# A change to a kernel

A Trainium2 kernel in raw Bass. Each change is traced through the code before it is run; then its result is given, and at the end why.

## The inputs

From the reference program:

~~~python
kernel_name = 'mk_vit_tower_d2_tok_img4096_r4_d197e6'
~~~

The reference program's inputs, by name, type and shape:

~~~text
x: float32 [32, 64, 64, 2]
L0_tok_A_abslog: float32 [64, 64]
L0_tok_A_phase: float32 [64, 64]
L0_attn_Wq: float32 [1024, 1024]
L0_attn_Wk: float32 [1024, 1024]
L0_attn_Wv: float32 [1024, 1024]
L0_attn_Wo: float32 [1024, 1024]
L0_ffn_w_idx: int32 [1024, 1024]
L0_ffn_absmax: float32 [16384]
L0_ffn_bias: float32 [1024]
L1_attn_W_in: float32 [4096, 1024]
L1_attn_conv_w: float32 [2048, 4]
L1_attn_conv_b: float32 [2048]
L1_attn_Wx: float32 [96, 2048]
L1_attn_dt_ln_w: float32 [64]
L1_attn_b_ln_w: float32 [16]
L1_attn_c_ln_w: float32 [16]
L1_attn_Wdt: float32 [2048, 64]
L1_attn_dt_bias: float32 [2048]
L1_attn_A: float32 [2048, 16]
L1_attn_D_param: float32 [2048]
L1_attn_W_out: float32 [1024, 2048]
L1_ffn_W_base: float32 [1024, 1024]
L1_ffn_b_base: float32 [1024]
L1_ffn_W_router: float32 [8, 1024]
L1_ffn_A: float32 [8, 16, 1024]
L1_ffn_B: float32 [8, 1024, 16]
~~~

## The kernel

This version passes the check below. Parts that the changes do not touch are left out, as marked.

~~~python
from contextlib import ExitStack
import numpy as np
import concourse.bass as bass
from concourse import mybir
F32 = mybir.dt.float32
F32R = mybir.dt.float32r
BF16 = mybir.dt.bfloat16
I32 = mybir.dt.int32
ALU = mybir.AluOpType
ACT = mybir.ActivationFunctionType
AXX = mybir.AxisListType.X
P = 128
NSEQ, S, E = 32, 64, 1024
NMODE = 64
KC = E // P
NB = 8
NBLK = NSEQ // NB
T = NB * S
DI = 2048
DC = DI // P
NST, RDT, TAPS = 16, 64, 4
PRM = RDT + 2 * NST
NEXP, RANK = 8, 16
LORA_SCALE = 2.0
PI = float(np.pi)
# ... lines 26 to 30 left out
RAW = 2
SPL = 4
AHEAD = 3
G = NST // 2
ND = P // NST
CCOL = {}
def constants():
    cols, at = [], 0
    def put(name, a):
        nonlocal at
        a = np.asarray(a, np.float32).reshape(P, -1)
        CCOL[name] = (at, a.shape[1])
        at += a.shape[1]
        cols.append(a)
# ... lines 45 to 51 left out
    ang = np.tile(np.repeat(ang, 2, axis=0), (2, 1))
# ... lines 53 to 68 left out
    put("t32", np.tile(np.arange(32), (P, 1)))
    put("t32x32", np.tile(32 * np.arange(32), (P, 1)))
# ... lines 71 to 75 left out
    put("tie", np.tile(np.tile(np.arange(NEXP, 0, -1), T // P), (P, 1)))
    return np.concatenate(cols, 1)
CONST_ARRAY = constants()
NCONST = CONST_ARRAY.shape[1]
TURN_HI, TURN_LO = 6.28125, 2 * PI - 6.28125
PI_IN = 3.1415925
LN_EXP = "natural_log_exp_and_others"
ROUND = 12582912.0
TAB_SIN, TAB_A, TAB_E, TAB_STEPS = [8, 16, 24, 32], 47, 49, 75
def bf16_parts(x):
    parts, rest = [], np.float32(x)
    for _ in range(3):
        bits = int(rest.view(np.uint32))
        top = np.uint32((bits + 0x7FFF + ((bits >> 16) & 1)) & 0xFFFF0000).view(np.float32)
        parts.append(float(top))
        rest = np.float32(rest - top)
    assert float(rest) == 0.0
    return parts
def code_parts(code):
    return [(n, p) for n, p in enumerate(bf16_parts(code)) if p != 0.0]
CODES = [(i, c) for i, c in enumerate(NF4) if c != 0.0]
MASKS = 6
HALF = KC * P // 2
def strip_use(i0, jj, n):
    return i0 // n + jj * (4 // n)
class Own:
    def __init__(self, eng, sem, start=0):
        self.eng, self.sem, self.start, self.n = eng, sem, start, 0
    def link(self, ins):
        self.n += 1
        ins.then_inc(self.sem, 1)
        self.eng.wait_ge(self.sem, self.start + self.n)
def tower(nc, ins, out, nblk=NBLK, stop=9):
    with ExitStack() as ctx:
        def sem(name):
            return ctx.enter_context(nc.semaphore(name))
        def sb(name, shape, dt=F32, c=ctx):
            return c.enter_context(nc.sbuf_tensor("sb_" + name, shape, dt))
        h0 = nc.dram_tensor("h_after_tok", [NBLK, P, KC, T], F32, kind="Internal").ap()
        w_ffn = nc.dram_tensor("w_ffn_dequantized", [KC, P, KC * P], F32, kind="Internal").ap()
        gates = nc.dram_tensor("gates", [NBLK, DC, P, T], F32, kind="Internal").ap()
        cst = sb("cst", [P, NCONST])
        wxT = sb("wxT", [P, DC, PRM])
        a_sb = sb("a_sb", [P, DC * NST])
        wr = sb("wr", [P, KC, NEXP])
        conv = sb("conv", [P, DC, TAPS + 3])
        bias = sb("bias", [P, KC, 2])
        lnw = sb("lnw", [P, 1])
        def C(name, a=0, n=None):
            c0, w = CCOL[name]
            return cst[:, c0 + a:c0 + (w if n is None else a + n)]
        with ExitStack() as c:
            hT = sb("hT", [P, KC, NSEQ, S], F32, c)
            coef = sb("coef", [P, S, NSEQ], F32, c)
            tab = sb("tab", [P, 4, S, 32], F32, c)
            xin = sb("xin", [P, 2, S, NSEQ], F32, c)
            etab = sb("etab", [P, 2, S, 32], F32, c)
            with ExitStack() as c2:
                wrk = sb("wrk", [P, 2, S, 32], F32, c2)
            dg = sb("dg", [P, len(CODES), 3, P], BF16, c)
            sb("over_wrk", [P, 1, 1024 + 128], F32, c)
# ... lines 137 to 175 left out
            sb("over_x", [P, 3 * KC, T], F32, c)
            gt = sb("gt", [P, 2, T], F32, c)
            wT = sb("wT", [P, T], F32, c)
            w16 = sb("w16", [P, T // P, P], F32, c)
            hwh = sb("hwh", [P, T], F32R, c)
            hwl = sb("hwl", [P, T], F32R, c)
        with ExitStack() as c:
            sb("over_bc", [P, 2 * NST, T], F32, c)
            xsh = sb("xsh", [P, T], F32R, c)
            xsl = sb("xsl", [P, T], F32R, c)
            pick = sb("pick", [P, 2, P], F32R, c)
        with ExitStack() as c:
            sb("under_bc", [P, 2 * NST - 6, T], F32, c)
            bc = sb("bc", [P, 2, T], F32, c)
            dA = sb("dA", [P, 2, 2, NB, S], F32, c)
            wst = sb("wst", [P, 4, 2, T], F32, c)
            dlt = sb("dlt", [P, 2, T], F32, c)
            du = sb("du", [P, 2, T], F32, c)
            gin = sb("gin", [P, 2, T], F32, c)
            spt = sb("spt", [P, 2, T], F32, c)
            wdt = sb("wdt", [RDT, 2, P], F32, c)
            dgD = sb("dgD", [P, 2, P], F32, c)
        with ExitStack() as c:
            yh = sb("yh", [P, DC, T], F32R, c)
            yl = sb("yl", [P, DC, T], F32R, c)
        psg = ctx.enter_context(nc.psum_tensor("psg", [P, 4, 512], F32))
        psx = ctx.enter_context(nc.psum_tensor("psx", [P, 4, 512], F32))
        s_cst = sem("s_cst")
        s_mode = sem("s_mode")
        s_x = sem("s_x")
# ... lines 206 to 226 left out
        s_act = sem("s_act")
        s_qk, s_perm, s_rot, s_logit = sem("s_qk"), sem("s_perm"), sem("s_rot"), sem("s_logit")
        s_ein, s_exp, s_prob, s_ptm, s_ptc = sem("s_ein"), sem("s_exp"), sem("s_prob"), sem("s_ptm"), sem("s_ptc")
        s_v, s_pv, s_ao, s_ah, s_al = sem("s_v"), sem("s_pv"), sem("s_ao"), sem("s_ah"), sem("s_al")
        s_conv, s_u, s_gt = sem("s_conv"), sem("s_u"), sem("s_gt")
        s_gst = [sem(f"s_gst{n}") for n in range(2)]
        s_gin = [sem(f"s_gin{n}") for n in range(2)]
        s_wdt = [sem(f"s_wdt{n}") for n in range(2)]
        s_prm, s_prms, s_prmA, s_xs = sem("s_prm"), sem("s_prms"), sem("s_prmA"), sem("s_xs")
        s_bcm, s_z = sem("s_bcm"), sem("s_z")
        s_bc = [sem("s_bc_b"), sem("s_bc_c")]
        s_dr, s_ur = sem("s_dr"), sem("s_ur")
        s_fx = sem("s_fx")
        s_settle = sem("s_settle")
        s_own = {n: sem(f"s_own_{n}") for n in ("norm", "soft", "conv", "prm", "sp", "y", "route")}
        s_dm, s_sp, s_sp1, s_sp2, s_dlt = sem("s_dm"), sem("s_sp"), sem("s_sp1"), sem("s_sp2"), sem("s_dlt")
        s_dA, s_w, s_scan, s_p, s_acc, s_y = sem("s_dA"), sem("s_w"), sem("s_scan"), sem("s_p"), sem("s_acc"), sem("s_y")
        s_xsh, s_xsl = sem("s_xsh"), sem("s_xsl")
        s_dgD = sem("s_dgD")
        s_yh, s_yl = sem("s_yh"), sem("s_yl")
        s_hs = sem("s_hs")
        s_rout, s_w16, s_wTm, s_wT, s_hw, s_hwh, s_hwl = (sem(n) for n in (
            "s_rout", "s_w16", "s_wTm", "s_wT", "s_hw", "s_hwh", "s_hwl"))
        s_rex = sem("s_rex")
        s_lora = sem("s_lora")
        CR_STRIP, CR_WL, CR_UPD, CR_CONV, CR_U, CR_GT = 1, 2, 4, 4, 2, 4
        CR_F, CR_MK = 2, 16
        CR_DM = 2
        CR_DLT, CR_SCAN, CR_ACC, CR_Y = 2, 2, 4, 2
        block = ctx.enter_context(nc.Block())
        LNU = 4 * KC
        def strip_done(b, i):
            return b * NSTRIP + i + 1 + CR_STRIP
        def settle(eng):
            eng.sem_inc(s_settle, 1)
        def loop(eng, n):
            settle(eng)
            return eng.Fori(0, n)
        def filter_tables_act(act):
            for t in range(4):
                act.wait_ge(s_tab, TAB_SIN[t])
                act.activation(tab[:, t, :, :], tab[:, t, :, :], ACT.Sin, bias=0.0).then_inc(s_tabA, 1)
            act.wait_ge(s_tab, TAB_A)
            act.activation(gco[:, 0:2, :], gco[:, 0:2, :], ACT.Sin).then_inc(s_tabA, 1)
            act.wait_ge(s_tab, TAB_E)
            act.activation(etab[:, :, :, :], etab[:, :, :, :], ACT.Exp).then_inc(s_tabA, 1)
            act.activation(gco[:, 2, :], mode[:, 0, :], ACT.Exp).then_inc(s_tabA, 1)
        @block.sync
        def _(sp):
            for dst, src in ((cst[:, :], ins["const"]), (wxT[:, :, :], ins["wx"]), (a_sb[:, :], ins["a"]),
                             (wr[:, :, :], ins["wr"]), (conv[:, :, :], ins["conv"]), (bias[:, :, :], ins["bias"]),
                             (lnw[0:PRM, :], ins["lnw"])):
                sp.dma_start(dst, src).then_inc(s_cst, 16)
            for r in (0, NMODE):
                sp.dma_start(mode[r:r + NMODE, 0, :], ins["abslog"]).then_inc(s_mode, 16)
# ... lines 282 to 285 left out
            def load_dq(m, q):
                sp.dma_start(dqi[:, q, :], ins["w_idx"][m, :, q * HALF:(q + 1) * HALF]).then_inc(s_dqi[q], 16)
                sp.dma_start(dqa[:, q, :], ins["absmax"][m, :, q * HALF:(q + 1) * HALF]).then_inc(s_dqi[q], 16)
            def store_dq(m, q):
                sp.wait_ge(s_dq, m * 2 + q + 1)
                sp.dma_start(w_ffn[m, :, q * HALF:(q + 1) * HALF], dqw[:, q, :]).then_inc(s_dqw[q], 16)
# ... lines 292 to 304 left out
            sp.wait_ge(s_h0, 16 * NBLK)
            def strips(b, i0, n4, src, s0):
                with loop(sp, n4) as jj:
                    for q in range(4):
                        i = i0 + q
                        sp.wait_ge(s_wl, b * NSTRIP + jj * 4 + (i - RAW) + 1 + CR_WL)
                        sp.dma_start(raw[:, i % RAW, :, :].rearrange("p k c -> p (k c)"), src[jj * 4 + (s0 + q)]
                                     ).then_inc(s_raw[i % RAW], 16)
# ... lines 313 to 330 left out
                    def load_gate(m, q):
                        sp.wait_ge(s_y, b * DC + m - 1 + CR_Y)
                        sp.dma_start(gin[:, q, :], gates[b, m]).then_inc(s_gin[q], 16)
# ... lines 334 to 357 left out
        def _(pool):
            pool.sem_inc(s_out, 16)
            pool.wait_ge(s_tab, TAB_A)
            for n, (_, code) in enumerate(CODES):
                for part, value in code_parts(code):
                    ins_ = pool.tensor_scalar(dg[:, n, part, :], C("ident"), value, None, ALU.mult)
            ins_.then_inc(s_dg, 1)
            pool.wait_ge(s_tab, TAB_STEPS)
            with pool.Fori(0, S // 2) as jj:
                for q in range(2):
                    f = jj * 2 + q
                    pool.wait_ge(s_px, f + 1)
                    pool.tensor_tensor(kmul[:, q, :, :].rearrange("p k (a b) -> p (k a) b", a=4),
                                       tab[:, 3, bass.ds(f, 1), :].rearrange("p o a -> p (o a)").unsqueeze(2).to_broadcast([P, 32, 32]),
                                       tab[:, 1, bass.ds(f, 1), :].to_broadcast([P, 32, 32]), ALU.mult).then_inc(s_py, 1)
            def split(b, i0, jj=0):
                i = b * NSTRIP + jj * 4 + i0
                pool.wait_ge(s_wh, i + 1)
                pool.tensor_tensor(wl[:, i0 % SPL, :, :], raw[:, i0 % RAW, :, :],
                                   wh[:, i0 % SPL, :, :].bitcast(F32), ALU.subtract).then_inc(s_wl, 1)
            def splits(b, i0, i1):
                for i in range(i0, i1):
                    split(b, i)
            def split_loop(b, i0, n4):
                with loop(pool, n4) as jj:
                    for q in range(4):
                        split(b, i0 + q, jj)
            pool.wait_ge(s_h0, 16 * NBLK)
            pool.sem_inc(s_wl, CR_WL)
            with pool.Fori(0, nblk) as b:
                if stop >= 2:
                    split_loop(b, QKV0, 6)
                    split_loop(b, WO0, 2)
                if stop >= 3:
                    split_loop(b, FFN0, 2)
                if stop >= 4:
                    split_loop(b, WIN0, 8)
                    splits(b, WOUT0, WOUT0 + AHEAD)
                    for q in range(2):
                        pool.wait_ge(s_bc[q], b + 1)
                    settle(pool)
                    pool.memset(dA[:, :, :, :, :].rearrange("p a n b s -> p (a n b s)"), 0.0).then_inc(s_z, 1)
                    with loop(pool, DC // 2) as jj:
                        for q in range(2):
                            for g in range(G):
                                pool.wait_ge(s_scan, b * DC * G + (jj * 2 + q) * G + g + 1 + CR_SCAN)
                                pool.tensor_tensor(wst[:, g % 4, :, :], wst[:, g % 4, :, :],
                                                   bc[:, 1:2, :].to_broadcast([P, 2, T]), ALU.mult).then_inc(s_p, 1)
                    splits(b, WOUT0 + AHEAD, WOUT0 + 4)
                    split_loop(b, WOUT0 + 4, 3)
                if stop >= 5:
                    splits(b, LA0, NSTRIP)
        @block.scalar
        def _(act):
            A = act.activation
            act.sem_inc(s_strip, CR_STRIP)
            act.wait_ge(s_mode, 32 * 2)
            act.wait_ge(s_cst, 16 * 7)
            filter_tables_act(act)
            with act.Fori(0, KC) as jj:
                for q in range(2):
                    act.wait_ge(s_dqi[q], jj * 32 + 32)
                    act.wait_ge(s_mk, jj * 30 + q * 15 + 1)
                    A(dqf[:, q, :], dqi[:, q, :], ACT.Copy).then_inc(s_dqf, 1)
                    for c in range(4):
                        f = jj * 8 + q * 4 + c
                        act.wait_ge(s_filt, f + 1 + CR_F)
                        A(hT[:, :, :, bass.ds(f, 1)].rearrange("p k c o -> p k (c o)"),
                          psg[:, c % 2, 0:KC * NSEQ].rearrange("p (k c) -> p k c", k=KC), ACT.Copy).then_inc(s_hT, 1)
            def split(b, i0, jj=0):
                act.wait_ge(s_raw[i0 % RAW], 16 * (b * (NSTRIP // RAW) + strip_use(i0, jj, RAW) + 1))
                if i0 < 4:
                    act.wait_ge(s_strip, b * NSTRIP + CR_STRIP)
                else:
                    act.wait_ge(s_strip, strip_done(b, jj * 4 + (i0 - SPL)))
                A(wh[:, i0 % SPL, :, :], raw[:, i0 % RAW, :, :], ACT.Copy).then_inc(s_wh, 1)
            def norm(b, L):
                for k in range(KC):
                    act.wait_ge(s_xc, b * LNU + L * KC + k + 1)
                    if k >= 2:
                        act.wait_ge(s_squ, b * LNU + L * KC + k - 1)
                    A(sq[:, k % 2, :], xc[:, k, :], ACT.Square).then_inc(s_sq, 1)
                act.wait_ge(s_squ, b * LNU + L * KC + KC)
                own = Own(act, s_act, b * U_ACT + min(L, 3) + L // 3)
                own.link(A(tA[:, :], psx[:, 1, :], ACT.Ln, bias=C("eps_ln")))
                A(tB[:, :], tA[:, :], ACT.Exp, scale=-0.5).then_inc(s_r0, 1)
                for k in range(KC):
                    act.wait_ge(s_xn, b * LNU + L * KC + k + 1)
                    A(xh[:, k, :], xc[:, k, :], ACT.Copy).then_inc(s_xh, 1)
            U_ACT = 4 + 1
            act.wait_ge(s_h0, 16 * NBLK)
            with act.Fori(0, nblk) as b:
                act.preload_act_table_set(LN_EXP)
                if stop >= 2:
                    for i in range(AHEAD):
                        split(b, i)
                    norm(b, 0)
                    for j in range(KC + 1):
                        if j >= 1:
                            act.wait_ge(s_ein, b * KC + j)
                            A(sm[:, :, :], sm[:, :, :], ACT.Exp, scale=0.125).then_inc(s_exp, 1)
                        if j < KC:
                            split(b, 3 * j + 3)
                        if j >= 1:
                            act.wait_ge(s_ptm, b * KC + j)
                            if j >= 2:
                                act.wait_ge(s_pv, b * KC + j - 1)
                            A(pT[:, :], psg[:, 3, :], ACT.Copy).then_inc(s_ptc, 1)
                        if j < KC:
                            split(b, 3 * j + 4)
                        if j >= 1:
                            act.wait_ge(s_ao, b * KC + j)
                            A(ah[:, j - 1, :], ao[:, :, :].rearrange("p b s -> p (b s)"), ACT.Copy).then_inc(s_ah, 1)
                        if j < KC:
                            split(b, 3 * j + 5)
                            act.wait_ge(s_strip, strip_done(b, 3 * j + 2))
                            if j >= 1:
                                act.wait_ge(s_pv, b * KC + j)
                            A(vf[:, :], psg[:, 2, :], ACT.Copy).then_inc(s_v, 1)
                    with loop(act, 2) as jj:
                        for q in range(4):
# ... lines 479 to 494 left out
                if stop >= 4:
                    norm(b, 2)
                    with loop(act, DC // 4) as jj:
                        for q in range(4):
# ... lines 499 to 501 left out
                            A(u[:, bass.ds(m, 1), :].rearrange("p o t -> p (o t)"),
                              cv[:, q % 2, :, :].rearrange("p b s -> p (b s)"), ACT.Silu,
                              bias=conv[:, bass.ds(m, 1), TAPS:TAPS + 1].rearrange("p o t -> p (o t)")).then_inc(s_u, 1)
                    with loop(act, DC // 4) as jj:
                        for q in range(4):
# ... lines 507 to 516 left out
                    act.wait_ge(s_prm, 2 * b + 1)
                    A(sq[0:PRM, 0, :], psx[0:PRM, 0, :], ACT.Square).then_inc(s_prms, 1)
                    act.wait_ge(s_prm, 2 * b + 2)
                    own = Own(act, s_act, b * U_ACT + 3)
                    own.link(A(tA[0:PRM, :], psx[0:PRM, 1, :], ACT.Ln, bias=C("eps_rms")[0:PRM, :]))
                    A(tB[0:PRM, :], tA[0:PRM, :], ACT.Exp, scale=-0.5).then_inc(s_prmA, 1)
                    act.wait_ge(s_xs, b + 1)
                    A(xsh[0:PRM, :], xs[0:PRM, :], ACT.Copy).then_inc(s_xsh, 1)
                    act.wait_ge(s_bcm, b * 2 + 2)
                    A(bc[:, 1, :], psg[:, 1, :], ACT.Copy).then_inc(s_bc[1], 1)
                    def soft1(m, q):
                        act.wait_ge(s_dm, b * DC + m + 1 + CR_DM)
                        A(spt[:, 0, :], psg[:, 3, :], ACT.Abs, bias=conv[:, bass.ds(m, 1), TAPS + 1:TAPS + 2].rearrange("p o t -> p (o t)")).then_inc(s_sp, 1)
                        act.wait_ge(s_sp, b * 2 * DC + 2 * m + 1)
                        A(spt[:, 0, :], spt[:, 0, :], ACT.Exp, scale=-1.0).then_inc(s_sp, 1)
                        A(dlt[:, q, :], psg[:, 3, :], ACT.Relu, bias=conv[:, bass.ds(m, 1), TAPS + 1:TAPS + 2].rearrange("p o t -> p (o t)"))
                    def soft2(m, q):
                        act.wait_ge(s_sp1, b * DC + m + 1)
                        A(spt[:, 1, :], spt[:, 1, :], ACT.Ln).then_inc(s_sp2, 1)
                    def diagonal(m, q):
                        act.wait_ge(s_y, b * DC + m - 1 + CR_Y)
                        A(dgD[:, q, :], C("ident"), ACT.Copy,
                          scale=conv[:, bass.ds(m, 1), TAPS + 2:TAPS + 3].rearrange("p o t -> p (o t)")).then_inc(s_dgD, 1)
                    def decay(m, q, g):
                        at = b * DC * G + m * G + g
                        act.wait_ge(s_dr, at + 1)
                        act.wait_ge(s_scan, at + 1)
                        for n in range(2):
                            ins_ = A(dA[:, g % 2, n, :, 1:S],
                                     psg[:, n, :].rearrange("p (b s) -> p b s", b=NB)[:, :, 1:S],
                                     ACT.Exp, scale=a_sb[:, bass.ds(m * NST + 2 * g + n, 1)])
                        ins_.then_inc(s_dA, 1)
                    def scan_step(m, q, more):
                        for g in range(G):
                            decay(m, q, g)
                            if more and g == 1:
                                soft1(m + 1, 1 - q)
                            if more and g == 3:
                                soft2(m + 1, 1 - q)
                            if more and g == 5:
                                diagonal(m + 1, 1 - q)
                    act.wait_ge(s_z, b + 1)
                    soft1(0, 0)
                    soft2(0, 0)
                    diagonal(0, 0)
                    with loop(act, DC // 2 - 1) as jj:
                        for q in range(2):
                            scan_step(jj * 2 + q, q, True)
                    scan_step(DC - 2, 0, True)
                    scan_step(DC - 1, 1, False)
                    act.wait_ge(s_y, (b + 1) * DC + CR_Y)
                    for m in range(DC):
                        A(yh[:, m, :], u[:, m, :], ACT.Copy).then_inc(s_yh, 1)
                    if stop >= 5:
                        with loop(act, 4) as jj:
                            for q in range(4):
                                split(b, WOUT0 + AHEAD + q, jj)
# ... lines 574 to 576 left out
                if stop >= 5:
# ... lines 578 to 581 left out
                    act.wait_ge(s_wTm, b + 1)
                    A(wT[:, :], psx[:, 1, :], ACT.Copy).then_inc(s_wT, 1)
                    act.wait_ge(s_hw, b + 1)
                    A(hwh[:, :], wT[:, :], ACT.Copy).then_inc(s_hwh, 1)
                    for i in range(BASE0 + 2, NSTRIP):
                        split(b, i)
        @block.tensor
        def _(pe):
# ... lines 590 to 592 left out
            with pe.Fori(0, KC) as jj:
                for q in range(2):
                    for c in range(4):
# ... lines 596 to 609 left out
                        ins_.then_inc(s_filt, 1)
            def strip(b, i0, jj, bank, X, Xl, start=True, stop_=True, k0=0):
                pe.wait_ge(s_wl, b * NSTRIP + jj * 4 + i0 + 1 + CR_WL)
                s_ = i0 % SPL
                n = 0
                for w_, x_ in ((wh, X), (wl, X), (wh, Xl)):
                    for k in range(KC):
                        ins_ = mm(psg[:, bank, :], w_[:, s_, k, :], x_[:, k0 + k, :],
                                  start=start and n == 0, stop=stop_ and n == 3 * KC - 1)
                        n += 1
                return ins_.then_inc(s_strip, 1)
            def normed(b, L):
                return (lambda k: pe.wait_ge(s_xh, b * LNU + L * KC + k + 1),
                        lambda k: pe.wait_ge(s_xl, b * LNU + L * KC + k + 1))
            def strip_pair(b, i0, jj, banks, X, Xl, ready, one_chunk=False):
                for s in range(2):
                    pe.wait_ge(s_wl, b * NSTRIP + jj * 4 + i0 + s + 1 + CR_WL)
# ... lines 627 to 641 left out
            def norm(b, L):
                if L == 0:
                    pe.wait_ge(s_h, 16 * b + 16)
                    for k in range(KC):
                        ins_ = mm(psx[:, 0, :], C("mean"), h[:, k, :], start=(k == 0), stop=(k == KC - 1))
                else:
                    pe.wait_ge(s_hs, (3 * b + L) * (KC + 1))
                    ins_ = mm(psx[:, 0, :], C("mean"), hs[:, :], start=True, stop=True)
                ins_.then_inc(s_mean, 1)
                for k in range(KC):
                    pe.wait_ge(s_sq, b * LNU + L * KC + k + 1)
                    mm(psx[:, 1, :], C("mean"), sq[:, k % 2, :], start=(k == 0), stop=(k == KC - 1)).then_inc(s_squ, 1)
            def upd(b, n):
                pe.wait_ge(s_upd, b * 40 + n + CR_UPD)
            def out_loop(b, i0, p, X, Xl, ready=None):
                with loop(pe, 2) as jj:
                    for q in range(4):
                        if ready and q < 2:
                            if q == 0:
                                upd(b, 8 * p + jj * 4 + 1 - 3)
                                strip_pair(b, i0, jj, (0, 1), X, Xl, ready)
                            continue
                        upd(b, 8 * p + jj * 4 + q - 3)
                        strip(b, i0 + q, jj, q, X, Xl)
            with pe.Fori(0, nblk) as b:
                if stop >= 2:
                    norm(b, 0)
                    for j in range(KC + 1):
# ... lines 670 to 697 left out
                        if j < KC:
                            if j >= 1:
                                pe.wait_ge(s_rot, b * 16 + 2 * j)
                            for t, (src, off) in enumerate(((qs, 1), (ks, 2))):
                                pe.wait_ge(s_qk, b * 16 + 2 * j + off)
                                mm(psx[:, t, :], C("swap"), src[:, :], start=True, stop=True).then_inc(s_perm, 1)
                            if j >= 1:
                                pe.wait_ge(s_v, b * KC + j)
# ... lines 706 to 731 left out
                if stop >= 4:
# ... lines 733 to 748 left out
                    pe.wait_ge(s_prms, b + 1)
                    mm(psx[0:PRM, 1, :], C("rms", 0, PRM)[0:PRM, :], sq[0:PRM, 0, :], start=True, stop=True).then_inc(s_prm, 1)
                    pe.wait_ge(s_xsl, b + 1)
                    pe.wait_ge(s_gt, (b + 1) * DC + CR_GT)
                    for q in range(2):
                        pe.wait_ge(s_gst[q], (b + 1) * 16 * (DC // 2) + 16)
                    for i in range(2):
                        mm(psg[:, i, :], pick[0:PRM, i, :], xsh[0:PRM, :], start=True, stop=False)
                        mm(psg[:, i, :], pick[0:PRM, i, :], xsl[0:PRM, :], start=False, stop=True).then_inc(s_bcm, 1)
                    def delta(m, half, q):
                        pe.wait_ge(s_dlt, b * DC + m + CR_DLT)
                        pe.wait_ge(s_wdt[q], 16 * (b * (DC // 2) + half + 1))
                        mm(psg[:, 3, :], wdt[:, q, :], xs[0:RDT, :], start=True, stop=True).then_inc(s_dm, 1)
                    def spread_of(dst, src, g, n):
                        r0 = 32 * ((2 * g + n) % 4)
                        v0 = CCOL["spread"][0] + (g // 2) * P
                        return mm(dst, cst[r0:r0 + 32, v0:v0 + P], src[r0:r0 + 32, :], start=True, stop=True)
                    def spreads(rate, drive):
                        if rate is not None:
                            m, q, g = rate
                            pe.wait_ge(s_dlt, b * DC + m + 1 + CR_DLT)
                            pe.wait_ge(s_dA, b * DC * G + m * G + g)
                        if drive is not None:
                            m, q, g = drive
                            pe.wait_ge(s_scan, b * DC * G + m * G + g + 1)
                        if rate is not None:
                            m, q, g = rate
                            spread_of(psg[:, 0, :], dlt[:, q, :], g, 0)
                            spread_of(psg[:, 1, :], dlt[:, q, :], g, 1).then_inc(s_dr, 1)
                        if drive is not None:
                            m, q, g = drive
                            spread_of(psx[:, 2 * (g % 2), :], du[:, q, :], g, 0)
                            spread_of(psx[:, 2 * (g % 2) + 1, :], du[:, q, :], g, 1).then_inc(s_ur, 1)
                    def sums(m, q, g):
                        if g == 0:
                            pe.wait_ge(s_y, b * DC + m + CR_Y)
                            pe.wait_ge(s_dgD, b * DC + m + 1)
                            mm(psg[:, 2, :], dgD[:, q, :], u[:, bass.ds(m, 1), :].rearrange("p o t -> p (o t)"), start=True, stop=False)
                        pe.wait_ge(s_p, b * DC * G + m * G + g + 1)
                        for n in range(2):
                            i = (2 * g + n) % 4
                            v0 = CCOL["gather"][0] + (g // 2) * 32
                            ins_ = mm(psg[32 * i:32 * i + 32, 2, :], cst[:, v0:v0 + 32], wst[:, g % 4, n, :],
                                      start=False, stop=(g >= G - 2))
                        ins_.then_inc(s_acc, 1)
                    def channels(m, half, q, first, last):
                        for g in range(G):
                            if g < G - 1:
                                spreads((m, q, g + 1), (m, q, g))
                            else:
                                spreads(None if last else (m + 1, 1 - q, 0), (m, q, g))
                            if g == 0 and not last:
                                delta(m + 1, half + q, 1 - q)
                            if g >= 3:
                                sums(m, q, g - 3)
                            elif not first:
                                sums(m - 1, 1 - q, g + G - 3)
# ... lines 806 to 816 left out
                    with loop(pe, 4) as jj:
                        for q in range(2):
                            upd(b, 16 + jj * 2 + q - 1)
                            if q == 0:
                                strip_pair(b, WOUT0, jj, (0, 0), yh, yl,
                                           (lambda k: pe.wait_ge(s_yh, b * DC + k + 1),
                                            lambda k: pe.wait_ge(s_yl, b * DC + k + 1)), one_chunk=True)
                            else:
                                strip(b, WOUT0 + 2, jj, q, yh, yl, True, False)
                                strip(b, WOUT0 + 3, jj, q, yh, yl, False, True, KC)
                if stop >= 5:
# ... lines 828 to 849 left out
                    for m in range(KC):
                        if m >= 4:
                            upd(b, 24 + m - 3)
                        for n, (w_, x_) in enumerate(((wh, hwh), (wl, hwh), (wh, hwl))):
                            ins_ = mm(psg[:, (m + 1) % 4, :], w_[:, LB0 % SPL, m, :], x_[:, :], start=(n == 0), stop=(n == 2))
                        ins_.then_inc(s_lora if m < KC - 1 else s_strip, 1)
                    upd(b, 32)
                    settle(pe)
                    out_loop(b, BASE0, 4, xh, xl)
        @block.vector
        def _(v):
# ... lines 861 to 882 left out
            ph = mode[:, 1, :]
            def reduce_turns(dst, ang, tmp, cols):
                own.link(ts(tmp, ang, 1.0 / (2 * PI), C("phase", cols, 1), ALU.mult, ALU.add))
                own.link(ts(tmp, tmp, ROUND, None, ALU.add))
                own.link(ts(tmp, tmp, ROUND, None, ALU.subtract))
                own.link(stt(dst, tmp, -TURN_HI, ang, ALU.mult, ALU.add))
                own.link(stt(dst, tmp, -TURN_LO, dst, ALU.mult, ALU.add))
                own.link(ts(dst, dst, C("phase_rad", cols, 1), None, ALU.add))
                own.link(ts(dst, dst, PI_IN, -PI_IN, ALU.min, ALU.max))
# ... lines 892 to 967 left out
            def newton(own, var, eps, r0, tmp):
                own.link(stt(tmp, var, eps, r0, ALU.add, ALU.mult))
                own.link(tt(tmp, tmp, r0, ALU.mult))
                own.link(ts(tmp, tmp, -0.5, 1.5, ALU.mult, ALU.add))
                own.link(tt(r0, r0, tmp, ALU.mult))
            def norm(b, L):
                v.wait_ge(s_mean, 4 * b + L + 1)
                for k in range(KC):
                    tt(xc[:, k, :], h[:, k, :], psx[:, 0, :], ALU.subtract).then_inc(s_xc, 1)
                v.wait_ge(s_r0, 4 * b + L + 1)
                newton(Own(v, s_own["norm"], b * 16 + L * 4), psx[:, 1, :], C("eps_ln"), tB[:, :], tA[:, :])
                for k in range(KC):
                    tt(xc[:, k, :], xc[:, k, :], tB[:, :], ALU.mult).then_inc(s_xn, 1)
                for k in range(KC):
                    v.wait_ge(s_xn, b * LNU + L * KC + k + 1)
                    v.wait_ge(s_xh, b * LNU + L * KC + k + 1)
                    tt(xl[:, k, :], xc[:, k, :], xh[:, k, :].bitcast(F32), ALU.subtract).then_inc(s_xl, 1)
            def hk(m):
                return h[:, bass.ds(m, 1), :].rearrange("p o t -> p (o t)")
            def start_sum(b, L):
                settle(v)
                v.memset(hs[:, :], 0.0).then_inc(s_hs, 1)
            def add_to_sum(b, L, m):
                v.wait_ge(s_upd, b * 40 + (L - 1) * 8 + m + 1 + CR_UPD)
                v.wait_ge(s_hs, (3 * b + L - 1) * (KC + 1) + m + 1)
                tt(hs[:, :], hs[:, :], hk(m), ALU.add).then_inc(s_hs, 1)
# ... lines 994 to 1007 left out
            def over_b(name, lo=0, hi=P):
                return C(name)[lo:hi, :].unsqueeze(1).to_broadcast([hi - lo, NB, S])
            with v.Fori(0, nblk) as b:
                if stop >= 2:
                    v.wait_ge(s_h, 16 * b + 16)
                    norm(b, 0)
                    for j in range(KC + 1):
                        if j >= 1:
# ... lines 1016 to 1025 left out
                            tt(sm[:, :, :], sm[:, :, :], smx[:, 0, :].unsqueeze(2).to_broadcast([P, NB, S]),
                               ALU.subtract).then_inc(s_ein, 1)
                            v.wait_ge(s_exp, b * KC + j)
                            own.link(v.tensor_reduce(smx[:, 1, :], sm[:, :, :], AXX, ALU.add))
# ... lines 1030 to 1049 left out
                        if j < KC:
                            for t, xcos in enumerate((qc, kc)):
                                v.wait_ge(s_qk, b * 16 + 2 * j + 1 + t)
                                v.wait_ge(s_perm, b * 16 + 2 * j + 1 + t)
                                tt(xcos[:, :], xcos[:, :], psx[:, t, :], ALU.add).then_inc(s_rot, 1)
                        if j >= 1:
                            v.wait_ge(s_ah, b * KC + j)
                            v.wait_ge(s_ao, b * KC + j)
                            tt(al[:, j - 1, :], ao[:, :, :].rearrange("p b s -> p (b s)"), ah[:, j - 1, :].bitcast(F32),
                               ALU.subtract).then_inc(s_al, 1)
                    add_loop(b, WO0, None, 1)
                if stop >= 3:
# ... lines 1062 to 1064 left out
                if stop >= 4:
# ... lines 1066 to 1073 left out
                            def tap(k):
                                return conv[:, bass.ds(m, 1), k:k + 1].rearrange("p o t -> p (o t)")
# ... lines 1076 to 1085 left out
                    newton(own, psx[0:PRM, 1, :], C("eps_rms")[0:PRM, :], tB[0:PRM, :], tA[0:PRM, :])
                    stt(xs[0:PRM, :], psx[0:PRM, 0, :], lnw[0:PRM, :], tB[0:PRM, :], ALU.mult, ALU.mult).then_inc(s_xs, 1)
                    v.wait_ge(s_xsh, b + 1)
                    tt(xsl[0:PRM, :], xs[0:PRM, :], xsh[0:PRM, :].bitcast(F32), ALU.subtract).then_inc(s_xsl, 1)
                    v.wait_ge(s_bcm, b * 2 + 1)
                    v.tensor_copy(bc[:, 0, :], psg[:, 0, :]).then_inc(s_bc[0], 1)
                    v.wait_ge(s_bc[0], b + 1)
                    v.wait_ge(s_bc[1], b + 1)
                    def um(m):
                        return u[:, bass.ds(m, 1), :].rearrange("p o t -> p (o t)")
                    def softplus1(m):
                        own = Own(v, s_own["sp"], b * 3 * DC + m * 3)
                        v.wait_ge(s_sp, b * 2 * DC + m * 2 + 2)
                        own.link(ts(spt[:, 1, :], spt[:, 0, :], 1.0, None, ALU.add))
                        stt(spt[:, 0, :], spt[:, 1, :], 1.0, spt[:, 0, :], ALU.subtract, ALU.subtract).then_inc(s_sp1, 1)
                    def softplus2(m, q):
                        own = Own(v, s_own["sp"], b * 3 * DC + m * 3 + 1)
                        v.wait_ge(s_sp2, b * DC + m + 1)
                        own.link(tt(spt[:, 1, :], spt[:, 1, :], spt[:, 0, :], ALU.subtract))
                        own.link(tt(dlt[:, q, :], dlt[:, q, :], spt[:, 1, :], ALU.add))
                        tt(du[:, q, :], dlt[:, q, :], um(m), ALU.mult).then_inc(s_dlt, 1)
                    def gated(m, q, half):
                        v.wait_ge(s_acc, b * DC * G + m * G + G + CR_ACC)
                        v.wait_ge(s_gin[q], 16 * (b * (DC // 2) + half + 1))
                        tt(um(m), psg[:, 2, :], gin[:, q, :], ALU.mult).then_inc(s_y, 1)
                    def drive(m, g):
                        v.wait_ge(s_ur, b * DC * G + m * G + g + 1)
                        x = psx[:, 2 * (g % 2):2 * (g % 2) + 2, :]
                        tt(x, x, bc[:, 0:1, :].to_broadcast([P, 2, T]), ALU.mult).then_inc(s_w, 1)
                    def scan_step(m, q, half, first, last):
                        for g in range(G):
                            at = b * DC * G + m * G + g
                            if g < G - 1:
                                drive(m, g + 1)
                            elif not last:
                                drive(m + 1, 0)
                            v.wait_ge(s_dA, at + 1)
                            v.wait_ge(s_w, at + 1)
                            v.wait_ge(s_acc, at + 1)
                            v.tensor_tensor_scan(wst[:, g % 4, :, :].rearrange("p n t -> p (n t)"),
                                                 dA[:, g % 2, :, :, :].rearrange("p n b s -> p (n b s)"),
                                                 psx[:, 2 * (g % 2):2 * (g % 2) + 2, :].rearrange("p n t -> p (n t)"), 0.0,
                                                 ALU.mult, ALU.add).then_inc(s_scan, 1)
                            if g == 2 and not first:
                                gated(m - 1, 1 - q, half - 1 if q == 0 else half)
                            if g == 2 and not last:
                                softplus1(m + 1)
                            if g == 5 and not last:
                                softplus2(m + 1, 1 - q)
                    softplus1(0)
                    softplus2(0, 0)
                    drive(0, 0)
                    scan_step(0, 0, 0, True, False)
                    with loop(v, DC // 2 - 1) as jj:
                        scan_step(jj * 2 + 1, 1, jj, False, False)
                        scan_step(jj * 2 + 2, 0, jj + 1, False, False)
                    scan_step(DC - 1, 1, DC // 2 - 1, False, True)
                    gated(DC - 1, 1, DC // 2 - 1)
                    for m in range(DC):
                        v.wait_ge(s_yh, b * DC + m + 1)
                        tt(yl[:, m, :], u[:, m, :], yh[:, m, :].bitcast(F32), ALU.subtract).then_inc(s_yl, 1)
                    start_sum(b, 3)
                    with loop(v, 4) as jj:
# ... lines 1149 to 1153 left out
                if stop >= 5:
# ... lines 1155 to 1157 left out
                    def by_e(a):
                        return a.rearrange("p (t e) -> p t e", e=NEXP)
                    def spread(a):
                        return a.unsqueeze(2).to_broadcast([P, T // P, NEXP])
                    lg, o1, o2, l2 = (rt[:, n, :] for n in range(4))
# ... lines 1163 to 1166 left out
                    for x, top, one in ((lg, m1, o1), (l2, m2, o2)):
# ... lines 1168 to 1172 left out
                        if x is lg:
                            own.link(stt(l2, o1, -3e38, lg, ALU.mult, ALU.add))
                    tt(ex, m2, m1, ALU.subtract).then_inc(s_rex, 1)
                    v.wait_ge(s_rex, 2 * b + 2)
                    own.link(ts(r1, ex, 1.0, None, ALU.add))
# ... lines 1178 to 1184 left out
                    v.tensor_copy(w16[:, :, :].rearrange("p t (e r) -> p t e r", r=RANK),
                                  by_e(o1).unsqueeze(3).to_broadcast([P, T // P, NEXP, RANK])).then_inc(s_w16, 1)
                    v.wait_ge(s_wT, b + 1)
                    v.wait_ge(s_strip, strip_done(b, LA0))
                    tt(wT[:, :], wT[:, :], psg[:, 0, :], ALU.mult).then_inc(s_hw, 1)
                    v.wait_ge(s_hw, b + 1)
                    v.wait_ge(s_hwh, b + 1)
                    tt(hwl[:, :], wT[:, :], hwh[:, :].bitcast(F32), ALU.subtract).then_inc(s_hwl, 1)
                    for m in range(KC):
                        if m < KC - 1:
# ... lines 1195 to 1201 left out
def strips_of(wT):
    i, o = wT.shape
    a = wT.reshape(i // (KC * P), KC, P, o // P, P).transpose(3, 0, 2, 1, 4)
    return a.reshape(o // P, i // (KC * P), P, KC * P)
# ... lines 1206 to 1214 left out
    conv = np.concatenate([n["L1_attn_conv_w"], n["L1_attn_conv_b"][:, None], n["L1_attn_dt_bias"][:, None],
                           n["L1_attn_D_param"][:, None]], 1)
# ... lines 1217 to 1231 left out
def kernel(**inputs):
# ... lines 1233 to 1236 left out
    for name, a in laid_out(inputs).items():
        a = np.ascontiguousarray(a)
        arrays[f"in_{name}"] = a
        aps[name] = nc.dram_tensor(f"in_{name}", a.shape, mybir.dt.from_np(a.dtype), kind="ExternalInput").ap()
    out = nc.dram_tensor("out_0", (NBLK, P, KC, T), F32, kind="ExternalOutput").ap()
# ... lines 1242 to 1246 left out
~~~

## The check

Each version is built for the chip and then run in the instruction-level simulator with its race detector on. The run must end, and the outputs must be finite and agree with the reference within bounds. A version can fail by a data race, a semaphore race, a deadlock, NaN or inf, wrong values, a read of memory that it has not written, or a refusal by the build. The simulator fills memory that was never written with NaN and refuses most reads of bytes that still belong to an earlier tile.

## Change 1, to the kernel above

~~~diff
--- before.py
+++ after.py
@@ -121,6 +121,7 @@
         conv = sb("conv", [P, DC, TAPS + 3])
         bias = sb("bias", [P, KC, 2])
         lnw = sb("lnw", [P, 1])
+        spread = sb("spread", [P, 4, P], F32R)
         def C(name, a=0, n=None):
             c0, w = CCOL[name]
             return cst[:, c0 + a:c0 + (w if n is None else a + n)]
@@ -185,12 +186,16 @@
             xsl = sb("xsl", [P, T], F32R, c)
             pick = sb("pick", [P, 2, P], F32R, c)
         with ExitStack() as c:
-            sb("under_bc", [P, 2 * NST - 6, T], F32, c)
+            sb("under_bc", [P, 2 * NST - 12, T], F32, c)
             bc = sb("bc", [P, 2, T], F32, c)
             dA = sb("dA", [P, 2, 2, NB, S], F32, c)
             wst = sb("wst", [P, 4, 2, T], F32, c)
-            dlt = sb("dlt", [P, 2, T], F32, c)
-            du = sb("du", [P, 2, T], F32, c)
+            dlt = sb("dlt", [P, T], F32, c)
+            du = sb("du", [P, T], F32, c)
+            rate_h = sb("rate_h", [P, 2, T], F32R, c)
+            rate_l = sb("rate_l", [P, 2, T], F32R, c)
+            drive_h = sb("drive_h", [P, 2, T], F32R, c)
+            drive_l = sb("drive_l", [P, 2, T], F32R, c)
             gin = sb("gin", [P, 2, T], F32, c)
             spt = sb("spt", [P, 2, T], F32, c)
             wdt = sb("wdt", [RDT, 2, P], F32, c)
@@ -236,6 +241,7 @@
         s_bcm, s_z = sem("s_bcm"), sem("s_z")
         s_bc = [sem("s_bc_b"), sem("s_bc_c")]
         s_dr, s_ur = sem("s_dr"), sem("s_ur")
+        s_hi, s_lo = sem("s_hi"), sem("s_lo")
         s_fx = sem("s_fx")
         s_settle = sem("s_settle")
         s_own = {n: sem(f"s_own_{n}") for n in ("norm", "soft", "conv", "prm", "sp", "y", "route")}
@@ -397,12 +403,23 @@
                         pool.wait_ge(s_bc[q], b + 1)
                     settle(pool)
                     pool.memset(dA[:, :, :, :, :].rearrange("p a n b s -> p (a n b s)"), 0.0).then_inc(s_z, 1)
-                    with loop(pool, DC // 2) as jj:
+                    def low_parts(m, q):
+                        pool.wait_ge(s_hi, b * DC + m + 1)
+                        pool.tensor_tensor(rate_l[:, q, :], dlt[:, :], rate_h[:, q, :].bitcast(F32), ALU.subtract)
+                        pool.tensor_tensor(drive_l[:, q, :], du[:, :], drive_h[:, q, :].bitcast(F32), ALU.subtract).then_inc(s_lo, 1)
+                    def products(m, q, last):
+                        for g in range(G):
+                            if g == 4 and not last:
+                                low_parts(m + 1, 1 - q)
+                            pool.wait_ge(s_scan, b * DC * G + m * G + g + 1 + CR_SCAN)
+                            pool.tensor_tensor(wst[:, g % 4, :, :], wst[:, g % 4, :, :],
+                                               bc[:, 1:2, :].to_broadcast([P, 2, T]), ALU.mult).then_inc(s_p, 1)
+                    low_parts(0, 0)
+                    with loop(pool, DC // 2 - 1) as jj:
                         for q in range(2):
-                            for g in range(G):
-                                pool.wait_ge(s_scan, b * DC * G + (jj * 2 + q) * G + g + 1 + CR_SCAN)
-                                pool.tensor_tensor(wst[:, g % 4, :, :], wst[:, g % 4, :, :],
-                                                   bc[:, 1:2, :].to_broadcast([P, 2, T]), ALU.mult).then_inc(s_p, 1)
+                            products(jj * 2 + q, q, False)
+                    products(DC - 2, 0, False)
+                    products(DC - 1, 1, True)
                     splits(b, WOUT0 + AHEAD, WOUT0 + 4)
                     split_loop(b, WOUT0 + 4, 3)
                 if stop >= 5:
@@ -446,6 +463,7 @@
                     A(xh[:, k, :], xc[:, k, :], ACT.Copy).then_inc(s_xh, 1)
             U_ACT = 4 + 1
             act.wait_ge(s_h0, 16 * NBLK)
+            A(spread[:, :, :], C("spread").rearrange("p (v c) -> p v c", v=4), ACT.Copy)
             with act.Fori(0, nblk) as b:
                 act.preload_act_table_set(LN_EXP)
                 if stop >= 2:
@@ -529,10 +547,14 @@
                         A(spt[:, 0, :], psg[:, 3, :], ACT.Abs, bias=conv[:, bass.ds(m, 1), TAPS + 1:TAPS + 2].rearrange("p o t -> p (o t)")).then_inc(s_sp, 1)
                         act.wait_ge(s_sp, b * 2 * DC + 2 * m + 1)
                         A(spt[:, 0, :], spt[:, 0, :], ACT.Exp, scale=-1.0).then_inc(s_sp, 1)
-                        A(dlt[:, q, :], psg[:, 3, :], ACT.Relu, bias=conv[:, bass.ds(m, 1), TAPS + 1:TAPS + 2].rearrange("p o t -> p (o t)"))
+                        A(dlt[:, :], psg[:, 3, :], ACT.Relu, bias=conv[:, bass.ds(m, 1), TAPS + 1:TAPS + 2].rearrange("p o t -> p (o t)"))
                     def soft2(m, q):
                         act.wait_ge(s_sp1, b * DC + m + 1)
                         A(spt[:, 1, :], spt[:, 1, :], ACT.Ln).then_inc(s_sp2, 1)
+                    def high_parts(m, q):
+                        act.wait_ge(s_dlt, b * DC + m + 1 + CR_DLT)
+                        A(rate_h[:, q, :], dlt[:, :], ACT.Copy)
+                        A(drive_h[:, q, :], du[:, :], ACT.Copy).then_inc(s_hi, 1)
                     def diagonal(m, q):
                         act.wait_ge(s_y, b * DC + m - 1 + CR_Y)
                         A(dgD[:, q, :], C("ident"), ACT.Copy,
@@ -554,10 +576,13 @@
                             if more and g == 3:
                                 soft2(m + 1, 1 - q)
                             if more and g == 5:
+                                high_parts(m + 1, 1 - q)
+                            if more and g == 5:
                                 diagonal(m + 1, 1 - q)
                     act.wait_ge(s_z, b + 1)
                     soft1(0, 0)
                     soft2(0, 0)
+                    high_parts(0, 0)
                     diagonal(0, 0)
                     with loop(act, DC // 2 - 1) as jj:
                         for q in range(2):
@@ -759,26 +784,32 @@
                         pe.wait_ge(s_dlt, b * DC + m + CR_DLT)
                         pe.wait_ge(s_wdt[q], 16 * (b * (DC // 2) + half + 1))
                         mm(psg[:, 3, :], wdt[:, q, :], xs[0:RDT, :], start=True, stop=True).then_inc(s_dm, 1)
-                    def spread_of(dst, src, g, n):
+                    def spread_of(dst, src, g, n, high):
                         r0 = 32 * ((2 * g + n) % 4)
-                        v0 = CCOL["spread"][0] + (g // 2) * P
-                        return mm(dst, cst[r0:r0 + 32, v0:v0 + P], src[r0:r0 + 32, :], start=True, stop=True)
+                        return mm(dst, spread[r0:r0 + 32, g // 2, :], src[r0:r0 + 32, :], start=high, stop=not high)
                     def spreads(rate, drive):
                         if rate is not None:
                             m, q, g = rate
-                            pe.wait_ge(s_dlt, b * DC + m + 1 + CR_DLT)
+                            pe.wait_ge(s_lo, b * DC + m + 1)
                             pe.wait_ge(s_dA, b * DC * G + m * G + g)
                         if drive is not None:
                             m, q, g = drive
                             pe.wait_ge(s_scan, b * DC * G + m * G + g + 1)
-                        if rate is not None:
-                            m, q, g = rate
-                            spread_of(psg[:, 0, :], dlt[:, q, :], g, 0)
-                            spread_of(psg[:, 1, :], dlt[:, q, :], g, 1).then_inc(s_dr, 1)
-                        if drive is not None:
-                            m, q, g = drive
-                            spread_of(psx[:, 2 * (g % 2), :], du[:, q, :], g, 0)
-                            spread_of(psx[:, 2 * (g % 2) + 1, :], du[:, q, :], g, 1).then_inc(s_ur, 1)
+                        for high in (True, False):
+                            if rate is not None:
+                                m, q, g = rate
+                                x = rate_h if high else rate_l
+                                spread_of(psg[:, 0, :], x[:, q, :], g, 0, high)
+                                rated = spread_of(psg[:, 1, :], x[:, q, :], g, 1, high)
+                                if not high:
+                                    rated.then_inc(s_dr, 1)
+                            if drive is not None:
+                                m, q, g = drive
+                                x = drive_h if high else drive_l
+                                spread_of(psx[:, 2 * (g % 2), :], x[:, q, :], g, 0, high)
+                                driven = spread_of(psx[:, 2 * (g % 2) + 1, :], x[:, q, :], g, 1, high)
+                                if not high:
+                                    driven.then_inc(s_ur, 1)
                     def sums(m, q, g):
                         if g == 0:
                             pe.wait_ge(s_y, b * DC + m + CR_Y)
@@ -1102,8 +1133,8 @@
                         own = Own(v, s_own["sp"], b * 3 * DC + m * 3 + 1)
                         v.wait_ge(s_sp2, b * DC + m + 1)
                         own.link(tt(spt[:, 1, :], spt[:, 1, :], spt[:, 0, :], ALU.subtract))
-                        own.link(tt(dlt[:, q, :], dlt[:, q, :], spt[:, 1, :], ALU.add))
-                        tt(du[:, q, :], dlt[:, q, :], um(m), ALU.mult).then_inc(s_dlt, 1)
+                        own.link(tt(dlt[:, :], dlt[:, :], spt[:, 1, :], ALU.add))
+                        tt(du[:, :], dlt[:, :], um(m), ALU.mult).then_inc(s_dlt, 1)
                     def gated(m, q, half):
                         v.wait_ge(s_acc, b * DC * G + m * G + G + CR_ACC)
                         v.wait_ge(s_gin[q], 16 * (b * (DC // 2) + half + 1))
@@ -1130,7 +1161,7 @@
                                 gated(m - 1, 1 - q, half - 1 if q == 0 else half)
                             if g == 2 and not last:
                                 softplus1(m + 1)
-                            if g == 5 and not last:
+                            if g == 4 and not last:
                                 softplus2(m + 1, 1 - q)
                     softplus1(0)
                     softplus2(0, 0)
~~~

### Trace

1. Hunks in order.
 - `spread`, [P, 4, P] F32R, becomes a persistent SBUF buffer of 2,048 bytes per partition.
 - The scan overlay changes. `under_bc` goes from 26 to 20 rows of 2,048 bytes. `dlt` and `du` become single buffers. `rate_h`, `rate_l`, `drive_h` and `drive_l` are added, each [P, 2, T] F32R.
 - Semaphores `s_hi` and `s_lo` are added.
 - Pool: `low_parts`, `products`, and a peeled loop.
 - ACT: one copy into `spread`, `dlt` without a slot, and `high_parts` in the prologue and at g == 5.
 - PE: each spread becomes a high and a low F32R matmul, gated by `s_lo`.
 - Vector: `softplus2` writes single `dlt`/`du` and moves from g == 5 to g == 4.

2. Overlay in bytes from the context base.
 - Old: bc 53248, dA 57344, wst 65536, dlt 81920, du 86016, gin 90112.
 - New: bc 40960, dA 45056, wst 53248, dlt 69632, du 71680, rate_h 73728, rate_l 77824, drive_h 81920, drive_l 86016, gin 90112.
 - The terms -12288 - 4096 + 16384 cancel, so gin, spt, wdt and dgD keep their offsets. Only `spread` adds 2 KiB overall. The total cannot be formed because lines 137 to 175 are left out.

3. Does a moved buffer land on live data, taking the sibling contexts to share this base?
 - `gt` follows `over_x` (24 × 2048 = 49152), so it covers 49152 to 53248. The new `dA[:, 1]` lies exactly there.
 - Pool's memset of dA could therefore overtake the DMA that stores gates. Pool waits `s_bc[q]` at b + 1. Both bc copies wait on `s_bcm`, and PE issues those matmuls only after `pe.wait_ge(s_gst[q], (b + 1) * 16 * (DC // 2) + 16)`. The stores have landed.
 - bc and the first half of dA cover the end of the 24 rows that `over_x` skips. PE finishes the WIN strips before the bcm matmuls, and MATMULs complete in program order by the Trainium skill's TensorE page, so `s_bcm` closes these reads.
 - Which buffers those rows hold is left out, and so is the place of `xs`.

4. `xsh` (65536), `xsl` (67584) and `pick` (69632 to 70656).
 - The new wst slot 3 covers xsh and xsl, and dlt covers pick. The first write into dlt is the Relu of `soft1(0, 0)` on ACT.
 - ACT has already passed `act.wait_ge(s_bcm, b * 2 + 2)`, so PE's reads of pick and xsh/xsl are over. wst slot 3 is first written at scan (0,3), later still.
 - The old wst slot 1 already covered pick, so pick cannot survive a block in either version. Its writer is not printed.

5. `yl`, 32768 to 65536, now covers bc, dA and wst slots 0 to 2.
 - Vector writes yl after `gated(DC - 1, ...)`, which waits for all `s_acc`. That implies PE's last reads of wst and Pool's last product, which is also the last read of bc. `yh` ends at 32768, below bc.

6. Is `spread` written before it is read?
 - ACT copies it once, after `s_cst` and `s_h0`, without an increment. The chain to PE is: a later ACT copy raises `s_hi`, Pool waits and raises `s_lo`, PE waits `s_lo`. ACT's queue is strict FIFO.
 - The Vector block's `def spread(a)` is local to that function, so PE's `spread_of` sees the buffer. The width is four P-wide columns, as the old index `(g // 2) * P` used.

7. Single `dlt`: can the Relu of channel m+1 overwrite channel m while Pool still reads it?
 - At g == 0 of channel m, PE runs `spreads((m,q,1),(m,q,0))`, which waits `s_lo >= b*DC + m + 1`, and only then `delta(m + 1, ...)`. `soft1(m+1)` waits that delta's `s_dm`, so `low_parts(m)` has finished.
 - `high_parts(m)` precedes on ACT, and `low_parts(m)` waited for its `s_hi`, so it has finished too. Vector's write of du(m+1) waits `s_sp2`, after the same Relu. The single buffers hold.

8. Slots of rate and drive. `high_parts(m+1, 1-q)` reuses the slot of m-1.
 - It follows `decay(m, q, 5)`, which waits `s_dr` of (m,5). PE issues that after every matmul of channel m-1, including drive (m-1,7). Pool's read of the old high half precedes `s_lo` of m-1, which PE waited for.
 - `low_parts(m+1)` waits `s_hi` and inherits the order.
 - For m = 0 and 1 nothing earlier in the block uses the slots. At b ≥ 1, steps 5 and 7 put the previous block's uses before `s_y`.

9. Semaphore counts. `s_hi` and `s_lo` each have one incrementing engine: one prologue call plus m+1 for m = 0..14, so 16 per block. The targets b*DC + m + 1 are 1, 2, …, 16 and then 17. In Pool, m = 0..13 come from the loop and 14 and 15 from the peeled calls, so q alternates rightly.
 - Neither half of `low_parts` reads the other, so the GpSimd warning about consecutive Pool instructions does not apply. Whether the unincremented rate write is covered by the drive's increment: core k works its share of the first before the second, and the second completes when all eight cores have signalled.

10. Deadlock, middle channel m = 5.
 - ACT at g == 5 has finished decay 5 and waits `s_dlt` of channel 6. Vector reaches `softplus2(6)` after scan 4, and needs drive (5,5) before that scan.
 - PE's `spreads((5,q,6),(5,q,5))` waits `s_dA` for decay 5 (done), `s_lo` of 5 (done) and, with credit 2, scan 3 (done). So it issues. Before it, at PE g = 4, comes sums(5,1), which needs product 1.
 - Scan 4 needs `s_acc` with credit 4, so sums(5,0), which needs product 0. Pool does products 0 to 3 before blocking at g == 4. `softplus2` also needs `s_sp2`, raised at ACT g == 3.
 - Had `softplus2` stayed at g == 5, Vector would first need drive 6. PE would then need decay 6, which sits behind `high_parts`. The move to g == 4 breaks that cycle.
 - At the boundary, rate (6,0) issues at PE g = 7 and waits `s_lo` of 6. Pool does `low_parts` before product 4, so sums through (5,3) do not depend on it.
 - First trip: delta(0) has to be issued by left-out PE lines 806 to 816. ACT then runs `soft1`, `soft2` and `high_parts(0,0)`, and Pool runs `low_parts(0,0)`. No ring appears. Last trip: `more` and `last` remove every m+1 call.

11. PSUM groups. Each destination bank gets `start=high` and then `stop=not high`. Banks psg 0, psg 1 and two psx banks stay open together, one group per bank, so no `first_mm` clears another group. The high and low halves share r0, hence the row tile, in each bank.
 - `s_dr` and `s_ur` ride on the low matmul of the second bank, after all earlier writes. Reuse waits are unchanged: `s_dA` for psg, `s_scan` for psx.

12. Values and operands. Both matmul operands are F32R, as for `pick` with `xsh`/`xsl`. Pool subtracts SBUF data only, never PSUM. The low half is dlt minus the rounded high half, so the sum restores the value to the split's precision, provided the spread constants are exact in F32R. Their `put` line is left out.
 - `softplus2` at g == 4 reads u(m+1), which nothing writes then. Own "sp" still counts three links per channel in the same order.

13. Weighing. No printed line gives a race or a cycle. The riskiest new access is Pool's memset of `dA[:, 1]` over `gt`, closed by PE's `s_gst` wait before the bcm matmuls. Next comes the single `dlt`, closed by the `s_lo` wait ahead of `delta`. What remains open is 2 KiB of space and the unseen overlay lines. The forecast is a pass.

Verdict before the run: it passes the check (chance of passing: 84 in 100).

### Result

The version passed the check. It also gave the right result on a Trainium2 chip.

## Why change 1 passed

A near version deadlocked:

~~~text
DeadlockException: Deadlock detected!
simulate(): machine quiescent with 9 timeline(s) still parked — deadlock:
  Core 0: DVE waits for PE, PE waits for ACT, ACT waits for DVE.
  The program has branches, so an instruction said to be still to come may never run.
  Core 0: DVE is stuck at I-8532 (TensorTensor, kernel.py:1145): s_ur (Sem169) is 5 and must be >= 6. PE I-5704 (Matmult, kernel.py:789) adds 1 on each pass of its loop, and PE is stuck in that loop at I-5773; 31 more instructions would add to it.
[cut]
~~~

From that version to this one:

~~~diff
--- before.py
+++ after.py
@@ -410,5 +410,5 @@
                     def products(m, q, last):
                         for g in range(G):
-                            if g == 5 and not last:
+                            if g == 4 and not last:
                                 low_parts(m + 1, 1 - q)
                             pool.wait_ge(s_scan, b * DC * G + m * G + g + 1 + CR_SCAN)
@@ -576,5 +576,5 @@
                             if more and g == 3:
                                 soft2(m + 1, 1 - q)
-                            if more and g == 4:
+                            if more and g == 5:
                                 high_parts(m + 1, 1 - q)
                             if more and g == 5:
~~~

The place most easily broken is where ACT blocks on `s_dlt` for the next channel. `high_parts(m + 1, 1 - q)` waits for `softplus2`, which Vector runs only after scan 4. Before that scan Vector runs `drive(m, 5)`. PE supplies it in `spreads((m, q, 6), (m, q, 5))`, whose rate half waits `s_dA` for `m * G + 6`, that is, decays 0 to 5.

This version keeps `if more and g == 5:` above `high_parts`. `decay(m, q, g)` comes first in the loop, so decay 5 is already issued when ACT blocks, and the ring stays open.

The near version has `g == 4` there. ACT then waits for Vector with decay 5 still behind it. The message fits channel 0: "s_ur (Sem169) is 5 and must be >= 6" is the wait of `drive(0, 5)`, and the ring is DVE on PE, PE on ACT, ACT on DVE. The ACT and PE waits are not printed; from the code they are likely `s_dlt` and `s_dA`.

Pool's `low_parts` also differs, at 5 against 4. It is not in the reported ring, and its move alone was not run.

The deciding rule comes from the code: an engine must not block before issuing what its own wait depends on. The chip result is a separate run.

The trace in hindsight. Step 10 decided it: with "ACT at g == 5 has finished decay 5", PE's wait of 6 on `s_dA` at channel 0 is met, and `s_ur` can reach 6. The step broke the ring on Vector's side, asking what follows if `softplus2` stayed at g == 5; the near version closes the same kind of ring from ACT's side.

The offsets recount: 20 × 2048 = 40960, and gin stays at 90112.

Step 2's total, step 3's sibling base, and the constants in step 12 rested on left-out lines, as did the first `delta` in step 10. The pass settles that the build fits, that the run ends, and that the values hold within bounds.

To carry over. When a split stage is inserted into engine loops that feed each other, list for each new blocking wait which later instructions of the same engine the awaited engine still needs, and check that they are issued before the wait.
